# A change to a kernel

A Trainium2 kernel in raw Bass. Each change is traced through the code before it is run; then its result is given, and at the end why.

## The inputs

From the reference program:

~~~python
kernel_name = 'mk_decoder_preln_d1_seqx_r8_60bef1'
~~~

The reference program's inputs, by name, type and shape:

~~~text
x: float32 [4, 256, 256]
fside_BxS2xS2_0: float32 [4, 256, 256]
ctx_1024: float32 [4, 256, 128]
L0_attn_conv_w: float32 [256, 1, 4]
L0_attn_conv_b: float32 [256]
L0_attn_xproj_w: float32 [160, 256]
L0_attn_dtproj_w: float32 [256, 128]
L0_attn_dtproj_b: float32 [256]
L0_attn_A_log: float32 [256, 16]
L0_attn_D_skip: float32 [256]
L0_ffn_w_gate_up: float32 [1408, 256]
L0_ffn_w_down: float32 [256, 704]
~~~

## The kernel

This version passes the check below. Parts that the changes do not touch are left out, as marked.

~~~python
from contextlib import ExitStack
import concourse.bass as bass
from concourse import mybir
F32 = mybir.dt.float32
BF16 = mybir.dt.bfloat16
ALU = mybir.AluOpType
ACT = mybir.ActivationFunctionType
AX = mybir.AxisListType
P = 128
MAGIC = 1.5 * 2 ** 23
QMAX = 127.0
LN_EPS = 1e-5
XEPS = 1e-6
FEPS = 1e-8
def decoder_layer(nc, x, w_in_t, w_out_t, channel, xproj_t, dtproj_t,
                  w_gate_up, w_down, out, bc_dram):
    NB, T, D = x.shape
    JT, H = T // P, D // P
    I = w_out_t.shape[1]
    R = dtproj_t.shape[0]
    NS = (xproj_t.shape[1] - R) // 2
    TAPS = channel.shape[1] - NS - 3
# ... lines 23 to 32 left out
    with ExitStack() as ctx:
        def sb(name, shape, dt=F32):
            return ctx.enter_context(nc.sbuf_tensor(name, shape, dt))
        def psum(name, shape):
            return ctx.enter_context(nc.psum_tensor(name, shape, F32))
        def sem(name):
            return ctx.enter_context(nc.semaphore(name))
        x_sb = sb("x_sb", [P, NB, JT, D])
# ... lines 41 to 50 left out
        ident = sb("ident", [P, P])
# ... lines 52 to 54 left out
        cdiag = sb("cdiag", [P, H, TAPS + 1, P])
        xn_t = sb("xn_t", [P, H, PAD + T])
        u_t = sb("u_t", [P, NB, H, T])
# ... lines 58 to 62 left out
        delta = sb("delta", [P, NB, H, T])
        du = sb("du", [P, NB, H, T])
        decay = sb("decay", [P, 4, H, SPS, T])
        bc = sb("bc", [P, 4, 2, SPS * T])
# ... lines 67 to 73 stand in the diff
        ve = [sb(f"ve{k}", [P, JT]) for k in range(3)]
        rstd = [sb(f"rstd{k}", [P, JT]) for k in range(3)]
        y2 = sb("y2", [P, JT, D])
        ax = sb("ax", [P, H])
        raw1 = sb("raw1", [P, NB, H])
        raw2 = sb("raw2", [P, NB])
        wmax = sb("wmax", [P, NB * (H + 1)])
# ... lines 81 to 123 left out
        q3 = sb("q3", [P, JT, D])
# ... lines 125 to 128 left out
        hs = sb("hs", [P, JT])
        rh = sb("rh", [P, JT])
        rk = sb("rk", [P, JT])
# ... lines 132 to 138 stand in the diff
        Qf = Q[:].rearrange("p k n -> p (k n)")
        def turned_bank(b):
            return Q[:, 2 * (b % 2)] if b else pA[:, 0]
        def conv_bank(b):
            return Q[:, 2 * (b % 2) + 1] if b else pA[:, 1]
        ld = {k: sem(f"ld_{k}") for k in
              ("x0", "x", "par", "proj", "w1", "w2", "fs", "ctx")}
        names = (
            "constants diag_ready0 diag_ready1 decay_zero qpad_zero A_exp A_ready "
            "wmax_ready raw_pre raw_ready w1_max w1_scale w1_rec w1_even w1_odd w2_round w1_turned w1_out w2_turned w2_out "
            "wsb_turned wsb_out "
            "st0 mv0 nm0 ve0 rstd0 xn_ready xn_turned xn_out conv0 conv_mm u_ready bc_mm dt_out "
# ... lines 151 to 157 stand in the diff
            "rsm2_ready as_ready ds_ready ad_back ad_max sc2_ready rc2_ready q2_ready q2_turned "
            "adq_ready dbc_mm dbc_ready o_mm t1_ready x2_ready "
# ... lines 160 to 163 left out
        S = {k: sem(k) for k in names}
        def turn(pe, dst, src):
            return pe.transpose(dst, src, ident[:])
        def wait_u(engine, b):
            if b:
                engine.wait_ge(S["u_ready"], H * b)
            else:
                engine.wait_ge(S["conv0"], H * TAPS)
# ... lines 172 to 174 left out
        def _(sp):
            xr = x.rearrange("b (j p) d -> p b j d", p=P)
            sp.dma_start(x_sb[:, 0], xr[:, 0]).then_inc(ld["x0"], 16)
# ... lines 178 to 180 left out
            for b in range(1, NB):
                sp.dma_start(x_sb[:, b], xr[:, b]).then_inc(ld["x"], 16)
# ... lines 183 to 197 left out
            for j in range(JT):
                sp.wait_ge(S[f"stored{j}"], 16 * NB)
        @block.gpsimd
        def _(pool):
            def constants():
                pool.memset(mhalf[:], -0.5).then_inc(S["constants"], 1)
                pool.memset(half[:], 0.5).then_inc(S["constants"], 1)
                pool.memset(ident[:], 0.0).then_inc(S["constants"], 1)
# ... lines 206 to 214 left out
            def diagonals(h):
                pool.wait_ge(ld["par"], 16)
                pool.wait_ge(S["constants"], 4)
                for k in range(TAPS + 1):
                    by = cw[:, h, k:k + 1] if k < TAPS else dsk[:, h:h + 1]
                    pool.tensor_scalar(cdiag[:, h, k], ident[:], by, 1.0, ALU.mult, ALU.mult).then_inc(S[f"diag_ready{h}"], 1)
            def var_eps(k, b):
# ... lines 222 to 224 left out
                pool.tensor_scalar(ve[k][:], mv[k][:, :, 1], LN_EPS, None, ALU.add).then_inc(S[f"ve{k}"], 1)
            def neg_mean(k, b):
# ... lines 227 to 230 left out
            def normalise(k, dst, src, b):
                pool.wait_ge(S[f"rstd{k}"], b + 1)
                pool.wait_ge(S[f"nm{k}"], b + 1)
                pool.tensor_scalar(dst[:, 1], src[:, 1], nm[k][:], rstd[k][:, 1:2], ALU.add, ALU.mult).then_inc(S[READ_RSTD[k]], 1)
# ... lines 235 to 238 left out
            def norm2(b):
                if b > 0:
                    pool.wait_ge(S["y2_turned"], b)
                normalise(1, y2, x_sb[:, b], b)
            def norm3(b):
# ... lines 244 to 247 left out
            def rsqrt(k, b):
# ... lines 249 to 254 left out
            def prep_du(b):
                pool.wait_ge(S["delta_ready"], b + 1)
                wait_u(pool, b)
                pool.tensor_tensor(du[:, b], delta[:, b], u_t[:, b], ALU.mult).then_inc(S["du_ready"], 1)
# ... lines 259 to 270 left out
            def smooth1(b):
                pool.wait_ge(S["rat_ready"], b + 1)
                pool.tensor_tensor(sq[:], rat[:], half[:], ALU.pow).then_inc(S["sq_ready"], 1)
            def floor1(b):
                pool.wait_ge(S["sq_ready"], b + 1)
                pool.tensor_scalar(sm[:], sq[:], XEPS, None, ALU.max).then_inc(S["sm_ready"], 1)
            def smooth2(b):
                pool.wait_ge(S["rat2_ready"], b + 1)
                pool.tensor_tensor(sq2[:], rat2[:], half[:, 0:1], ALU.pow).then_inc(S["sq2_ready"], 1)
            def floor2(b):
                pool.wait_ge(S["sq2_ready"], b + 1)
                pool.tensor_scalar(sm2[:], sq2[:], XEPS, None, ALU.max).then_inc(S["sm2_ready"], 1)
            def residual2(b):
                pool.wait_ge(S["t1_ready"], JT * (b + 1))
                pool.tensor_tensor(x_sb[:, b], x_sb[:, b], t1[:], ALU.add).then_inc(S["x2_ready"], 1)
            def gated3(b, j, c):
                pool.wait_ge(S["gf_ready"], 4 * b + 2 * j + c + 1)
                up = gf[:, j, 1, c * CH:(c + 1) * CH]
                pool.tensor_tensor(up, up, gf[:, j, 0, c * CH:(c + 1) * CH], ALU.mult).then_inc(S["gated_ready"], 1)
            def final(b, j):
                pool.wait_ge(S["t2_ready"], JT * b + j + 1)
                pool.tensor_tensor(x_sb[:, b, j], x_sb[:, b, j], t2[:, j], ALU.add).then_inc(S["o_ready"], 1)
# ... lines 293 to 297 left out
            drive_step(1, 3); drive_step(1, 4); var_eps(1, 0); neg_mean(1, 0); rsqrt(1, 0); drive_step(1, 5)
            norm2(0); drive_step(1, 6); drive_step(1, 7); smooth1(0); prep_du(2); floor1(0); drive_step(2, 0)
            drive_step(2, 1); drive_step(2, 2); prep_du(3); drive_step(2, 3); drive_step(2, 4); drive_step(2, 5)
            drive_step(2, 6); var_eps(1, 1); neg_mean(1, 1); rsqrt(1, 1); drive_step(2, 7); norm2(1)
            drive_step(3, 0); drive_step(3, 1); drive_step(3, 2); smooth2(0); smooth1(1); floor2(0); floor1(1)
            drive_step(3, 3); drive_step(3, 4); drive_step(3, 5); drive_step(3, 6); drive_step(3, 7); residual2(0)
            neg_mean(2, 0); var_eps(2, 0); rsqrt(2, 0); norm3(0); var_eps(1, 2); neg_mean(1, 2); rsqrt(1, 2)
# ... lines 305 to 315 stand in the diff
            act.activation(negA[:], par[:, :, TAPS + 3:], ACT.Exp).then_inc(S["A_exp"], 1)
            def diagonals(h):
                act.wait_ge(ld["par"], 16)
                act.wait_ge(S["constants"], 4)
                for k in range(TAPS + 1):
                    by = cw[:, h, k:k + 1] if k < TAPS else dsk[:, h:h + 1]
                    act.activation(cdiag[:, h, k], ident[:], ACT.Copy, scale=by).then_inc(S[f"diag_ready{h}"], 1)
            def prep_out(b):
# ... lines 324 to 326 left out
                else:
                    act.wait_ge(S["conv0"], H * TAPS)
                    if b > 1:
                        act.wait_ge(S["conv_mm"], H * (b - 1))
                act.activation(xn_t[:, :, PAD:PAD + T], turned_bank(b).rearrange("p (h t) -> p h t", h=H),
                               ACT.Copy).then_inc(S["xn_out"], 1)
            def prep_u(b, h):
                act.wait_ge(S["conv_mm"], H * b)
                act.activation(u_t[:, b, h], conv_bank(b)[:, h * T:(h + 1) * T], ACT.Identity, bias=cb[:, h:h + 1])\
                   .then_inc(S["u_ready"], 1)
            def prep_dt(b):
# ... lines 338 to 340 left out
                act.activation(dt_t[:], conv_bank(b)[:, 0:T], ACT.Copy).then_inc(S["dt_out"], 1)
            def store_bc(b):
                act.wait_ge(S["bc_out"], b + 1)
                act.dma_start(bc_dram[b], bc_rows[:]).then_inc(S["bc_stored"], 16)
            def store_out(b, j):
                act.wait_ge(S["o_ready"], JT * b + j + 1)
                act.dma_start(out[b, j * P:(j + 1) * P], x_sb[:, b, j]).then_inc(S[f"stored{j}"], 16)
            def prep_abs(b):
# ... lines 349 to 354 left out
            def prep_exp(b):
# ... lines 356 to 359 left out
            def prep_ln(b):
                act.wait_ge(S["z_exp_ready"], NB if b == NB - 2 else b + 1)
                act.activation(z_ln[:, b % 2], z_ln[:, b % 2], ACT.Ln, bias=1.0).then_inc(S["z_ln_ready"], 1)
            def decay_step(b, s):
# ... lines 364 to 371 left out
                for h in range(H):
                    for n in range(SPS):
# ... lines 374 to 384 stand in the diff
                    act.wait_ge(S["x_back"], b)
                act.activation(xs_t[:, h], pA[:, 1, h * T:(h + 1) * T], ACT.Copy, scale=rsm[:, h:h + 1]).then_inc(S["xs_ready"], 1)
            def quant1w(b):
# ... lines 388 to 390 left out
                for k in range(2):
                    act.activation(q1[:, 2 + k], pA[:, 1, k * D:(k + 1) * D], ACT.Copy, scale=rc1[:, 2 + k:3 + k], bias=MAGIC)\
                       .then_inc(S["q1w"], 1)
            def quant1x(b):
# ... lines 395 to 400 left out
            def unmagic1x(b):
                act.wait_ge(S["q1x_turned"], b + 1)
                act.activation(xq_t[:].rearrange("p h t -> p (h t)"), pA[:, 0], ACT.Copy, bias=-MAGIC).then_inc(S["xq_ready"], 1)
            def unmagic1w(b):
                act.wait_ge(S["q1w_turned"], b + 1)
                act.activation(wq_t[:].rearrange("p h t -> p (h t)"), pA[:, 1], ACT.Copy, bias=-MAGIC).then_inc(S["wq_ready"], 1)
            def out_xbc(b):
# ... lines 408 to 410 left out
                act.activation(xbc[:], pA[:, 0, 0:T], ACT.Copy).then_inc(S["xbc_ready"], 1)
            def tanh1(b):
                act.wait_ge(S["gu_ready"], 2 * b + 1)
                act.activation(th[:], gu[:, 0], ACT.Tanh, scale=0.5).then_inc(S["th_ready"], 1)
            def quant2(b):
# ... lines 416 to 419 left out
            def unmagic2(b):
                act.wait_ge(S["q2_turned"], b + 1)
                act.activation(adq[:].rearrange("p k t -> p (k t)"), pX[:], ACT.Copy, bias=-MAGIC).then_inc(S["adq_ready"], 1)
            def out_dbc(b):
# ... lines 424 to 426 left out
                act.activation(dbc[:], pX[:, 0:D], ACT.Copy).then_inc(S["dbc_ready"], 1)
            def unmagic3(b):
# ... lines 429 to 431 left out
                act.activation(x3q_t[:].rearrange("p h t -> p (h t)"), Q[:, 0], ACT.Copy, bias=-MAGIC).then_inc(S["x3q_ready"], 1)
            def scale_w(b, h):
# ... lines 434 to 437 left out
                act.activation(ws_t[:, h], fs_t[:, b, h], ACT.Copy, scale=sm[:, h:h + 1]).then_inc(S["ws_ready"], 1)
            def scale_ctx(b):
# ... lines 440 to 443 left out
                act.activation(ds_t[:], ctx_t[:, b], ACT.Copy, scale=sm2[:]).then_inc(S["ds_ready"], 1)
            def quant3(b):
# ... lines 446 to 449 left out
                act.activation(q3[:, 0], y3[:, 0], ACT.Copy, scale=rc3[:, 0:1], bias=MAGIC).then_inc(S["q3a_ready"], 1)
            def quant4(b, j):
# ... lines 452 to 454 left out
                act.activation(qf[:, j, 0:F], tf[:, j], ACT.Copy, scale=rk[:, j:j + 1], bias=MAGIC).then_inc(S["qf_ready"], 1)
            def smooth_a(b):
                act.wait_ge(S["rsm2_ready"], b + 1)
                act.activation(a_t[:], a_t[:], ACT.Copy, scale=rsm2[:]).then_inc(S["as_ready"], 1)
            def tanh3(b, j):
                act.wait_ge(S["gf_ready"], 4 * b + 2 * j + 2)
                act.wait_ge(S["hx_ready"], b + 1)
                act.activation(tf[:, j], gf[:, j, 0], ACT.Tanh, scale=hx[:, b, j:j + 1]).then_inc(S["tf_ready"], 1)
            def unmagic4(b, j):
                act.wait_ge(S["qf_turned"], JT * b + j + 1)
                act.activation(hq_t[:, j].rearrange("p c t -> p (c t)"), Qf[:, j * 1024:j * 1024 + FC * P], ACT.Copy,
                               bias=-MAGIC).then_inc(S["hq_ready"], 1)
            def round_w1(c):
                act.wait_ge(S["w1_rec"], 1)
                act.activation(w1[:, c], w1[:, c], ACT.Copy, scale=w1r[:, c:c + 1], bias=MAGIC).then_inc(S["w1_even"], 1)
            def w1_group(h, k):
# ... lines 471 to 475 left out
            def w2_group(h):
                act.wait_ge(S["w2_turned"], h + 1)
                act.activation(w2q_t[:, :, h * P:(h + 1) * P], Qf[:, (1 - h) * 1024:(1 - h) * 1024 + FC * P].rearrange("p (c o) -> p c o", c=FC),
                               ACT.Copy, bias=-MAGIC).then_inc(S["w2_out"], 1)
            def out_ws1(k):
                act.wait_ge(S["wsb_turned"], k + 1)
                n = min(FC, FO - FC * k) * P
                act.activation(ws1[:].rearrange("p g f -> p (g f)")[:, FC * P * k:FC * P * k + n], Qf[:, (1 - k) * 1024:(1 - k) * 1024 + n], ACT.Copy)\
                   .then_inc(S["wsb_out"], 1)
            def out_ws2():
                act.wait_ge(S["wsb_turned"], 3)
# ... lines 487 to 516 stand in the diff
                pe.wait_ge(S["z_abs_ready"], H * (b + 1))
                pe.wait_ge(S["z_pos_ready"], H * (b + 1))
                pe.wait_ge(S["bc_out"], b + 1)
# ... lines 520 to 528 left out
            def prep_conv(b):
# ... lines 530 to 533 left out
                for h in range(H):
                    if b == 1:
                        pe.wait_ge(S[f"diag_ready{h}"], TAPS + 1)
# ... lines 537 to 540 left out
            def prep_dt(b):
# ... lines 542 to 546 left out
            def prep_bc(b):
                wait_u(pe, b)
                pe.wait_ge(ld["proj"], 16 * 2)
                for h in range(H):
                    ins = pe.matmul(turned_bank(b)[0:E, 0:T], xbc_t[:, h], u_t[:, b, h], start=(h == 0), stop=(h == H - 1))
                ins.then_inc(S["bc_mm"], 1)
            def prep_pre(b):
                pe.wait_ge(S["dt_out"], b + 1)
                for h in range(H):
                    ins = pe.matmul(conv_bank(b)[:, h * T:(h + 1) * T], dtp_t[:, h * P:(h + 1) * P], dt_t[:], start=True, stop=True)
                ins.then_inc(S["pre_mm"], 1)
            def sum_step(b, s):
# ... lines 559 to 587 stand in the diff
                ins.then_inc(S["y2_turned"], 1)
            def back1w(b):
                pe.wait_ge(S["ws_ready"], H * (b + 1))
                pe.wait_ge(S["xs_ready"], H * (b + 1))
                for j in range(JT):
                    for h in range(H):
                        ins = turn(pe, pA[:, 1, j * D + h * P:j * D + (h + 1) * P], ws_t[:, h, j * P:(j + 1) * P])
# ... lines 595 to 601 stand in the diff
                ins.then_inc(S["x_back"], 1)
            def turn_q1w(b):
                pe.wait_ge(S["q1w"], 2 * (b + 1))
                for h in range(H):
                    for j in range(JT):
                        ins = turn(pe, pA[:, 1, h * T + j * P:h * T + (j + 1) * P], q1[:, 2 + j, h * P:(h + 1) * P])
                ins.then_inc(S["q1w_turned"], 1)
            def turn_q1x(b):
# ... lines 610 to 614 left out
            def mm_xbc(b):
# ... lines 616 to 620 left out
            def mm1(b):
# ... lines 622 to 628 left out
            def back2(b):
# ... lines 630 to 638 left out
            def turn_q2(b):
# ... lines 640 to 643 left out
            def mm_dbc(b):
# ... lines 645 to 649 left out
            def mm2(b):
# ... lines 651 to 654 left out
            def turn_q3(b):
# ... lines 656 to 665 left out
            def mm3(b, j, c):
# ... lines 667 to 679 left out
            def turn_qf(b, j):
# ... lines 681 to 685 left out
            def mm4(b, j):
# ... lines 687 to 691 left out
            def turn_w1(h, k):
# ... lines 693 to 702 left out
            def turn_w2(h):
# ... lines 704 to 709 left out
            def mm_ws1(k):
                pe.wait_ge(S["w1_scale"], 1)
                pe.wait_ge(S["w2_out"], k + 1)
                for c in range(FC * k, min(FC * (k + 1), FO)):
                    o = (1 - k) * 1024 + (c - FC * k) * P
                    ins = pe.matmul(Qf[:, o:o + P], w1s[:, c:c + 1].to_broadcast([P, P]), ident[:], start=True, stop=True)
                ins.then_inc(S["wsb_turned"], 1)
            def mm_ws2():
                pe.wait_ge(S["wsb_out"], 1)
                for h in range(H):
                    ins = pe.matmul(Q[:, 2, h * P:(h + 1) * P], w1s[:, FO + h:FO + h + 1].to_broadcast([P, P]), ident[:], start=True, stop=True)
# ... lines 721 to 744 stand in the diff
                for j in range(JT):
                    dve.bn_stats(st[k][:, j], src[:, j]).then_inc(S[f"st{k}"], 1)
# ... lines 747 to 758 left out
            def prep_stats(b):
                if b == 0:
                    dve.wait_ge(ld["x0"], 16)
                else:
                    dve.wait_ge(ld["x"], 16 * (NB - 1))
# ... lines 764 to 780 left out
            def prep_bc(b):
# ... lines 782 to 785 left out
            def prep_relu(b):
# ... lines 787 to 792 left out
            def prep_delta(b):
                dve.wait_ge(S["z_ln_ready"], b + 1)
                dve.wait_ge(S["z_pos_ready"], H * (b + 1))
                dve.tensor_tensor(delta[:, b], z_ln[:, b % 2], z_pos[:, b % 2], ALU.add).then_inc(S["delta_ready"], 1)
            def du_first():
                dve.wait_ge(S["delta_ready"], 1)
                dve.tensor_tensor(du[:, 0], delta[:, 0], u_t[:, 0], ALU.mult).then_inc(S["du0"], 1)
            def scan(b, s):
# ... lines 801 to 806 left out
                dve.tensor_tensor_scan(hid[:, r].rearrange("p h n t -> p (h n t)"),
                                       decay[:, s % 4].rearrange("p h n t -> p (h n t)"),
                                       drive[:, r].rearrange("p h n t -> p (h n t)"),
                                       0.0, ALU.mult, ALU.add).then_inc(S["scanned"], 1)
            def weigh(b, s):
# ... lines 812 to 814 left out
                if g >= 2:
                    dve.wait_ge(S["summed"], g - 1)
# ... lines 817 to 824 stand in the diff
            def norm2(b):
                if b > 0:
                    dve.wait_ge(S["y2_turned"], b)
                normalise(1, y2, x_sb[:, b], b)
            def amax_x(b):
                dve.wait_ge(S["y2_turned"], b + 1)
                abs_max(ax[:], pA[:, 1].rearrange("p (h t) -> p h t", h=H), "ax_ready")
            def ratio_x(b):
                dve.wait_ge(S["ax_ready"], b + 1)
                dve.wait_ge(S["raw_ready"], 2)
                dve.scalar_tensor_tensor(rat[:], ax[:], XEPS, raw1[:, b], ALU.max, ALU.mult).then_inc(S["rat_ready"], 1)
            def inv_smooth1(b):
# ... lines 837 to 840 left out
            def max_w(b):
                dve.wait_ge(S["w_back"], b + 1)
                abs_max(am1[:, 2:4], pA[:, 1].rearrange("p (j d) -> p j d", j=2), "w_max")
            def scale_w1(b):
                dve.wait_ge(S["w_max"], b + 1)
                dve.tensor_scalar(sc1[:, 2:4], am1[:, 2:4], XEPS, 1.0 / QMAX, ALU.max, ALU.mult).then_inc(S["sc1w_ready"], 1)
            def inv_w1(b):
# ... lines 848 to 851 left out
            def max_x(b):
                dve.wait_ge(S["x_back"], b + 1)
                abs_max(am1[:, 0:2], pA[:, 0].rearrange("p (j d) -> p j d", j=2), "x_max")
            def scale_x1(b):
# ... lines 856 to 859 left out
            def inv_x1(b):
# ... lines 861 to 864 left out
            def gate_up1(b):
                dve.wait_ge(S["h_mm"], b + 1)
                dve.wait_ge(S["xbc_ready"], b + 1)
# ... lines 868 to 872 left out
            def gate1(b):
                dve.wait_ge(S["th_ready"], b + 1)
                dve.scalar_tensor_tensor(th[:], th[:], 1.0, gu[:, 0], ALU.add, ALU.mult).then_inc(S["a1_ready"], 1)
            def up1(b):
# ... lines 877 to 880 left out
            def amax_a(b):
                dve.wait_ge(S["a_ready"], b + 1)
                abs_max(ax2[:], a_t[:], "ax2_ready")
            def ratio_a(b):
                dve.wait_ge(S["ax2_ready"], b + 1)
                dve.scalar_tensor_tensor(rat2[:], ax2[:], XEPS, raw2[:, b:b + 1], ALU.max, ALU.mult).then_inc(S["rat2_ready"], 1)
            def inv_smooth2(b):
                dve.wait_ge(S["sm2_ready"], b + 1)
                dve.reciprocal(rsm2[:], sm2[:]).then_inc(S["rsm2_ready"], 1)
            def max_ad(b):
                dve.wait_ge(S["ad_back"], b + 1)
                abs_max(am2[:], pX[:].rearrange("p (k i) -> p k i", k=4), "ad_max")
            def scale_ad(b):
# ... lines 894 to 897 left out
            def inv_ad(b):
# ... lines 899 to 902 left out
            def expert_out(b):
# ... lines 904 to 910 left out
            def stats3(b):
                dve.wait_ge(S["x2_ready"], b + 1)
                stats(2, x_sb[:, b], b)
            def norm3(b):
# ... lines 915 to 918 left out
            def max3(b):
                dve.wait_ge(S["y3_ready"], JT * (b + 1))
                abs_max(am3[:], y3[:], "am3_ready")
            def scale3(b):
                dve.wait_ge(S["am3_ready"], b + 1)
                dve.tensor_scalar(sc3[:], am3[:], 1.0 / QMAX, FEPS, ALU.mult, ALU.max).then_inc(S["sc3_ready"], 1)
            def inv3(b):
# ... lines 926 to 930 left out
            def quant3(b):
# ... lines 932 to 934 left out
                dve.tensor_scalar(q3[:, 1], y3[:, 1], rc3[:, 1:2], MAGIC, ALU.mult, ALU.add).then_inc(S["q3b_ready"], 1)
            def gate_up3(b, j, c):
# ... lines 937 to 939 left out
            def open3(b, j):
                dve.wait_ge(S["tf_ready"], JT * b + j + 1)
                dve.wait_ge(S["gated_ready"], 4 * b + 2 * j + 2)
                dve.scalar_tensor_tensor(tf[:, j], tf[:, j], 1.0, gf[:, j, 1], ALU.add, ALU.mult).then_inc(S["pf_ready"], 1)
            def max4(b, j):
                dve.wait_ge(S["pf_ready"], JT * b + j + 1)
                abs_max(am4[:, j:j + 1], tf[:, j], "am4_ready")
            def scale4(b, j):
# ... lines 948 to 950 left out
            def inv4(b, j):
                dve.wait_ge(S["hs_ready"], JT * b + j + 1)
                dve.reciprocal(rh[:, j:j + 1], hs[:, j:j + 1]).then_inc(S["rh_ready"], 1)
            def factor4(b, j):
                dve.wait_ge(S["rh_ready"], JT * b + j + 1)
                dve.tensor_tensor(rk[:, j:j + 1], rh[:, j:j + 1], k3[:, b, j:j + 1], ALU.mult).then_inc(S["rk_ready"], 1)
            def down(b, j):
# ... lines 958 to 960 left out
                dve.scalar_tensor_tensor(t2[:, j], Q[:, 2 * j, 0:D], hs[:, j:j + 1], ws2[:], ALU.mult, ALU.mult).then_inc(S["t2_ready"], 1)
# ... lines 962 to 967 left out
            def wmax_inv():
                dve.wait_ge(S["wmax_ready"], NB + 2)
                dve.tensor_scalar(wmax[:], wmax[:], XEPS, None, ALU.max).then_inc(S["raw_pre"], 1)
                dve.wait_ge(S["raw_pre"], 1)
                dve.reciprocal(raw1[:].rearrange("p b h -> p (b h)"), wmax[:, 0:NB * H]).then_inc(S["raw_ready"], 1)
                dve.reciprocal(raw2[:], wmax[:, NB * H:]).then_inc(S["raw_ready"], 1)
# ... lines 974 to 985 left out
            def round_w1(c):
                dve.wait_ge(S["w1_rec"], 1)
                dve.tensor_scalar(w1[:, c], w1[:, c], w1r[:, c:c + 1], MAGIC, ALU.mult, ALU.add).then_inc(S["w1_odd"], 1)
            def round_w2(h):
                dve.wait_ge(S["w1_rec"], 1)
                dve.wait_ge(S["qpad_zero"], 1)
                dve.tensor_scalar(w2[:, h, 0:F], w2[:, h, 0:F], w1r[:, FO + h:FO + h + 1], MAGIC, ALU.mult, ALU.add).then_inc(S["w2_round"], 1)
# ... lines 993 to 996 left out
            prep_stats(2); max_w1(1); prep_bc(0); max_w1(2); max_w1(3); prep_norm(2); max_w2(0); wmax_in(0)
            prep_relu(0); wmax_in(1); prep_stats(3); wmax_in(2); max_w2(1); wmax_in(3); prep_delta(0); scale_w12()
            du_first(); wmax_ctx(0); round_w1(1); wmax_ctx(1); round_w1(3); wmax_inv(); round_w2(0); prep_norm(3)
            round_w2(1); scan(0, 0); prep_bc(1); weigh(0, 0); scan(0, 1); round_w1(5); weigh(0, 1); scan(0, 2)
            round_w1(7); weigh(0, 2); scan(0, 3); prep_relu(1); weigh(0, 3); scan(0, 4); round_w1(9); weigh(0, 4)
            scan(0, 5); prep_delta(1); scan(0, 6); weigh(0, 5); weigh(0, 6); scan(0, 7); weigh(0, 7); scan(1, 0)
            prep_bc(2); weigh(1, 0); scan(1, 1); weigh(1, 1); scan(1, 2); residual1(0); prep_bc(3); stats2(0)
            weigh(1, 2); scan(1, 3); scan(1, 4); weigh(1, 3); norm2(0); weigh(1, 4); scan(1, 5); prep_relu(2)
            weigh(1, 5); amax_x(0); scan(1, 6); ratio_x(0); prep_delta(2); weigh(1, 6); scan(1, 7); inv_smooth1(0)
            prep_relu(3); weigh(1, 7); scan(2, 0); max_x(0); weigh(2, 0); scale_x1(0); scan(2, 1); inv_x1(0)
            prep_delta(3); weigh(2, 1); max_w(0); scan(2, 2); scale_w1(0); weigh(2, 2); inv_w1(0); scan(2, 3)
            weigh(2, 3); scan(2, 4); residual1(1); weigh(2, 4); scan(2, 5); stats2(1); weigh(2, 5); scan(2, 6)
# ... lines 1009 to 1034 stand in the diff
    (NB, T, _), E = shapes["x"], shapes["xproj_t"][1] - shapes["dtproj_t"][0]
    bc_dram = nc.dram_tensor("bc_dram", (NB, E, T), F32, kind="Internal").ap()
    decoder_layer(nc, *aps.values(), out, bc_dram)
# ... lines 1038 to 1059 left out
~~~

## The check

Each version is built for the chip and then run in the instruction-level simulator with its race detector on. The run must end, and the outputs must be finite and agree with the reference within bounds. A version can fail by a data race, a semaphore race, a deadlock, NaN or inf, wrong values, a read of memory that it has not written, or a refusal by the build. The simulator fills memory that was never written with NaN and refuses most reads of bytes that still belong to an earlier tile.

## Change 1, to the kernel above

~~~diff
--- before.py
+++ after.py
@@ -67,7 +67,6 @@
         drive = sb("drive", [P, 2, H, SPS, T])
         hid = sb("hid", [P, 2, H, SPS, T])
         prod = sb("prod", [P, 2, H, SPS, T])
-        y_sb = sb("y_sb", [P, H, T])
         st = [sb(f"st{k}", [P, JT, 6]) for k in range(3)]
         mv = [sb(f"mv{k}", [P, JT, 2]) for k in range(3)]
         nm = [sb(f"nm{k}", [P, 1]) for k in range(3)]
@@ -132,7 +131,7 @@
         qf = w2[:]
         hq_t = sb("hq_t", [P, JT, FC, P], BF16)
         t2 = sb("t2", [P, JT, D])
-        pY = psum("pY", [P, H, T])
+        pY = psum("pY", [P, JT, D])
         pX = psum("pX", [P, 512])
         pA = psum("pA", [P, 2, 512])
         Q = psum("Q", [P, 4, 512])
@@ -151,7 +150,7 @@
             "bc_out bc_stored bc_load0 bc_load1 bc_load2 bc_load3 dt_mm pre_mm z_abs_ready z_exp_ready z_ln_ready z_pos_ready delta_ready "
             "du_ready du0 "
             "decay_ready drive_ready scanned weighed summed "
-            "y_skip y_ready y_turned x1_ready st1 mv1 nm1 ve1 rstd1 y2_ready y2_turned ax_ready rat_ready "
+            "y_skip x1_ready st1 mv1 nm1 ve1 rstd1 y2_ready y2_turned ax_ready rat_ready "
             "sq_ready sm_ready rsm_ready xs_ready ws_ready x_back w_back x_max w_max sc1x_ready sc1w_ready "
             "rc1x_ready rc1w_ready q1x q1w q1x_turned q1w_turned xq_ready wq_ready xbc_mm xbc_ready h_mm "
             "gu_ready th_ready a1_ready a_ready ax2_ready rat2_ready sq2_ready sm2_ready "
@@ -305,11 +304,11 @@
             norm2(2); smooth2(1); floor2(1); smooth1(2); floor1(2); gated3(0, 0, 0); gated3(0, 0, 1)
             gated3(0, 1, 0); gated3(0, 1, 1); residual2(1); var_eps(2, 1); neg_mean(2, 1); rsqrt(2, 1); norm3(1)
             var_eps(1, 3); neg_mean(1, 3); rsqrt(1, 3); norm2(3); final(0, 0); smooth2(2); floor2(2); smooth1(3)
-            final(0, 1); floor1(3); gated3(1, 0, 0); gated3(1, 0, 1); gated3(1, 1, 0); gated3(1, 1, 1); residual2(2)
-            var_eps(2, 2); neg_mean(2, 2); rsqrt(2, 2); norm3(2); final(1, 0); smooth2(3); floor2(3); final(1, 1)
-            gated3(2, 0, 0); gated3(2, 0, 1); gated3(2, 1, 0); gated3(2, 1, 1); residual2(3); var_eps(2, 3)
-            neg_mean(2, 3); rsqrt(2, 3); norm3(3); final(2, 0); final(2, 1); gated3(3, 0, 0); gated3(3, 0, 1)
-            gated3(3, 1, 0); gated3(3, 1, 1); final(3, 0); final(3, 1)
+            final(0, 1); floor1(3); gated3(1, 0, 0); gated3(1, 0, 1); gated3(1, 1, 0); gated3(1, 1, 1)
+            residual2(2); var_eps(2, 2); neg_mean(2, 2); rsqrt(2, 2); norm3(2); final(1, 0); smooth2(3); floor2(3)
+            final(1, 1); gated3(2, 0, 0); gated3(2, 0, 1); gated3(2, 1, 0); gated3(2, 1, 1); residual2(3)
+            var_eps(2, 3); neg_mean(2, 3); rsqrt(2, 3); norm3(3); final(2, 0); final(2, 1); gated3(3, 0, 0)
+            gated3(3, 0, 1); gated3(3, 1, 0); gated3(3, 1, 1); final(3, 0); final(3, 1)
         @block.scalar
         def _(act):
             act.wait_ge(ld["par"], 16)
@@ -374,11 +373,6 @@
                         k = SPS * s + n
                         act.activation(decay[:, r, h, n, 1:T], delta[:, b, h, 1:T], ACT.Exp,
                                        scale=negA[:, h, k:k + 1]).then_inc(S["decay_ready"], 1)
-            def out_y(b):
-                act.wait_ge(S["y_skip"], b + 1)
-                if b > 0:
-                    act.wait_ge(S["y_turned"], b)
-                act.activation(y_sb[:], pY[:], ACT.Copy).then_inc(S["y_ready"], 1)
             def scale_x(b, h):
                 act.wait_ge(S["rsm_ready"], b + 1)
                 if b > 0:
@@ -487,30 +481,31 @@
                 act.activation(ws2[:], Q[:, 2, 0:D], ACT.Copy).then_inc(S["wsb_out"], 1)
             diagonals(0); prep_out(0); prep_dt(0); prep_out(1); prep_abs(0); prep_exp(0); prep_ln(0); prep_u(1, 0)
             prep_out(2); prep_u(1, 1); decay_step(0, 0); round_w1(0); decay_step(0, 1); round_w1(2)
-            decay_step(0, 2); prep_out(3); prep_dt(1); decay_step(0, 3); store_bc(1); round_w1(4); decay_step(0, 4)
-            prep_abs(1); decay_step(0, 5); prep_exp(1); decay_step(0, 6); prep_ln(1); decay_step(0, 7); round_w1(6)
-            decay_step(1, 0); round_w1(8); prep_u(2, 0); round_w1(10); prep_u(2, 1); decay_step(1, 1); prep_u(3, 0)
-            decay_step(1, 2); prep_u(3, 1); decay_step(1, 3); out_y(0); store_bc(2); prep_dt(2); decay_step(1, 4)
-            decay_step(1, 5); store_bc(3); decay_step(1, 6); prep_dt(3); prep_abs(2); decay_step(1, 7); prep_exp(2)
-            prep_abs(3); prep_exp(3); prep_ln(2); prep_ln(3); decay_step(2, 0); scale_x(0, 0); scale_w(0, 0)
-            scale_x(0, 1); scale_w(0, 1); decay_step(2, 1); w1_group(0, 0); decay_step(2, 2); out_y(1); quant1x(0)
-            decay_step(2, 3); w1_group(0, 1); unmagic1x(0); decay_step(2, 4); out_xbc(0); quant1w(0); w1_group(0, 2)
-            decay_step(2, 5); w1_group(1, 0); decay_step(2, 6); w2_group(0); decay_step(2, 7); w1_group(1, 1)
-            unmagic1w(0); out_ws1(0); w1_group(1, 2); decay_step(3, 0); w2_group(1); tanh1(0); decay_step(3, 1)
-            decay_step(3, 2); out_ws1(1); decay_step(3, 3); out_ws2(); out_y(2); decay_step(3, 4); scale_ctx(0)
-            scale_w(1, 0); decay_step(3, 5); scale_x(1, 0); smooth_a(0); scale_x(1, 1); decay_step(3, 6)
-            scale_w(1, 1); decay_step(3, 7); quant2(0); quant1x(1); unmagic1x(1); unmagic2(0); quant1w(1)
-            out_xbc(1); out_dbc(0); unmagic1w(1); tanh1(1); out_y(3); quant3(0); unmagic3(0); scale_ctx(1)
-            smooth_a(1); scale_w(2, 0); scale_x(2, 0); scale_w(2, 1); scale_x(2, 1); quant2(1); tanh3(0, 0)
-            unmagic2(1); out_dbc(1); tanh3(0, 1); quant1x(2); quant1w(2); unmagic1x(2); unmagic1w(2); out_xbc(2)
-            quant4(0, 0); tanh1(2); unmagic4(0, 0); quant4(0, 1); unmagic4(0, 1); quant3(1); store_out(0, 0)
-            scale_ctx(2); smooth_a(2); unmagic3(1); store_out(0, 1); scale_w(3, 0); scale_w(3, 1); scale_x(3, 0)
-            scale_x(3, 1); tanh3(1, 0); quant2(2); unmagic2(2); quant1x(3); out_dbc(2); quant1w(3); tanh3(1, 1)
-            unmagic1x(3); unmagic1w(3); quant4(1, 0); out_xbc(3); unmagic4(1, 0); tanh1(3); quant4(1, 1)
-            unmagic4(1, 1); store_out(1, 0); quant3(2); scale_ctx(3); smooth_a(3); unmagic3(2); store_out(1, 1)
-            tanh3(2, 0); quant2(3); tanh3(2, 1); unmagic2(3); out_dbc(3); quant4(2, 0); quant4(2, 1); unmagic4(2, 0)
-            unmagic4(2, 1); quant3(3); store_out(2, 0); unmagic3(3); store_out(2, 1); tanh3(3, 0); tanh3(3, 1)
-            quant4(3, 0); quant4(3, 1); unmagic4(3, 0); unmagic4(3, 1); store_out(3, 0); store_out(3, 1)
+            decay_step(0, 2); prep_out(3); prep_dt(1); decay_step(0, 3); store_bc(1); round_w1(4)
+            decay_step(0, 4); prep_abs(1); decay_step(0, 5); prep_exp(1); decay_step(0, 6); prep_ln(1)
+            decay_step(0, 7); round_w1(6); decay_step(1, 0); round_w1(8); prep_u(2, 0); round_w1(10); prep_u(2, 1)
+            decay_step(1, 1); prep_u(3, 0); decay_step(1, 2); prep_u(3, 1); decay_step(1, 3); store_bc(2)
+            prep_dt(2); decay_step(1, 4); decay_step(1, 5); store_bc(3); decay_step(1, 6); prep_dt(3); prep_abs(2)
+            decay_step(1, 7); prep_exp(2); prep_abs(3); prep_exp(3); prep_ln(2); prep_ln(3); decay_step(2, 0)
+            scale_x(0, 0); scale_w(0, 0); scale_x(0, 1); scale_w(0, 1); decay_step(2, 1); w1_group(0, 0)
+            decay_step(2, 2); quant1x(0); decay_step(2, 3); w1_group(0, 1); unmagic1x(0); decay_step(2, 4)
+            out_xbc(0); quant1w(0); w1_group(0, 2); decay_step(2, 5); w1_group(1, 0); decay_step(2, 6)
+            w2_group(0); decay_step(2, 7); w1_group(1, 1); unmagic1w(0); out_ws1(0); w1_group(1, 2)
+            decay_step(3, 0); w2_group(1); tanh1(0); decay_step(3, 1); decay_step(3, 2); out_ws1(1)
+            decay_step(3, 3); out_ws2(); decay_step(3, 4); scale_ctx(0); scale_w(1, 0); decay_step(3, 5)
+            scale_x(1, 0); smooth_a(0); scale_x(1, 1); decay_step(3, 6); scale_w(1, 1); decay_step(3, 7)
+            quant2(0); quant1x(1); unmagic1x(1); unmagic2(0); quant1w(1); out_xbc(1); out_dbc(0); unmagic1w(1)
+            tanh1(1); quant3(0); unmagic3(0); scale_ctx(1); smooth_a(1); scale_w(2, 0); scale_x(2, 0)
+            scale_w(2, 1); scale_x(2, 1); quant2(1); tanh3(0, 0); unmagic2(1); out_dbc(1); tanh3(0, 1); quant1x(2)
+            quant1w(2); unmagic1x(2); unmagic1w(2); out_xbc(2); quant4(0, 0); tanh1(2); unmagic4(0, 0)
+            quant4(0, 1); unmagic4(0, 1); quant3(1); store_out(0, 0); scale_ctx(2); smooth_a(2); unmagic3(1)
+            store_out(0, 1); scale_w(3, 0); scale_w(3, 1); scale_x(3, 0); scale_x(3, 1); tanh3(1, 0); quant2(2)
+            unmagic2(2); quant1x(3); out_dbc(2); quant1w(3); tanh3(1, 1); unmagic1x(3); unmagic1w(3); quant4(1, 0)
+            out_xbc(3); unmagic4(1, 0); tanh1(3); quant4(1, 1); unmagic4(1, 1); store_out(1, 0); quant3(2)
+            scale_ctx(3); smooth_a(3); unmagic3(2); store_out(1, 1); tanh3(2, 0); quant2(3); tanh3(2, 1)
+            unmagic2(3); out_dbc(3); quant4(2, 0); quant4(2, 1); unmagic4(2, 0); unmagic4(2, 1); quant3(3)
+            store_out(2, 0); unmagic3(3); store_out(2, 1); tanh3(3, 0); tanh3(3, 1); quant4(3, 0); quant4(3, 1)
+            unmagic4(3, 0); unmagic4(3, 1); store_out(3, 0); store_out(3, 1)
         @block.tensor
         def _(pe):
             def prep_banks_free(b):
@@ -559,29 +554,25 @@
                 g = STEPS * b + s
                 pe.wait_ge(S["weighed"], g + 1)
                 if s == 0 and b > 0:
-                    pe.wait_ge(S["y_ready"], b)
+                    pe.wait_ge(S["x1_ready"], b)
                 for n in range(SPS):
-                    ins = pe.matmul(pY[:], ident[:], prod[:, s % 2, :, n, :], start=(s == 0 and n == 0),
-                                    stop=False, skip_group_check=True)
+                    for h in range(H):
+                        for j in range(JT):
+                            ins = pe.matmul(pY[:, j, h * P:(h + 1) * P], prod[:, s % 2, h, n, j * P:(j + 1) * P], ident[:],
+                                            start=(s + n + h + j == 0), stop=False, is_transpose=True, skip_group_check=True)
                 ins.then_inc(S["summed"], 1)
             def skip_y(b):
                 for h in range(H):
-                    ins = pe.matmul(pY[:, h], cdiag[:, h, TAPS], u_t[:, b, h], start=False, stop=(h == H - 1), skip_group_check=True)
+                    for j in range(JT):
+                        ins = pe.matmul(pY[:, j, h * P:(h + 1) * P], u_t[:, b, h, j * P:(j + 1) * P], cdiag[:, h, TAPS],
+                                        start=False, stop=(h == H - 1), skip_group_check=True)
                 ins.then_inc(S["y_skip"], 1)
-            def turn_y(b):
-                pe.wait_ge(S["y_ready"], b + 1)
-                if b > 0:
-                    pe.wait_ge(S["xbc_ready"], b)
-                else:
-                    prep_banks_free(0)
-                for j in range(JT):
-                    for h in range(H):
-                        ins = turn(pe, pA[:, 0, j * D + h * P:j * D + (h + 1) * P], y_sb[:, h, j * P:(j + 1) * P])
-                ins.then_inc(S["y_turned"], 1)
             def turn_y2(b):
                 pe.wait_ge(S["y2_ready"], JT * (b + 1))
                 if b > 0:
                     pe.wait_ge(S["gu_ready"], 2 * b)
+                else:
+                    prep_banks_free(NB - 1)
                 for h in range(H):
                     for j in range(JT):
                         ins = turn(pe, pA[:, 1, h * T + j * P:h * T + (j + 1) * P], y2[:, j, h * P:(h + 1) * P])
@@ -595,7 +586,10 @@
                 ins.then_inc(S["w_back"], 1)
             def back1x(b):
                 pe.wait_ge(S["xs_ready"], H * (b + 1))
-                pe.wait_ge(S["x1_ready"], b + 1)
+                if b > 0:
+                    pe.wait_ge(S["xbc_ready"], b)
+                else:
+                    prep_banks_free(NB - 1)
                 for j in range(JT):
                     for h in range(H):
                         ins = turn(pe, pA[:, 0, j * D + h * P:j * D + (h + 1) * P], xs_t[:, h, j * P:(j + 1) * P])
@@ -721,24 +715,24 @@
                 ins.then_inc(S["wsb_turned"], 1)
             prep_turn(0); prep_bc(0); prep_dt(0); prep_turn(1); prep_pre(0); prep_conv(1); prep_turn(2)
             prep_conv(2); prep_bc(1); prep_dt(1); prep_turn(3); sum_step(0, 0); prep_pre(1); sum_step(0, 1)
-            sum_step(0, 2); prep_conv(3); sum_step(0, 3); sum_step(0, 4); sum_step(0, 5); sum_step(0, 6); prep_bc(2)
-            sum_step(0, 7); prep_dt(2); skip_y(0); prep_bc(3); prep_dt(3); turn_y(0); sum_step(1, 0); prep_pre(2)
-            sum_step(1, 1); sum_step(1, 2); prep_pre(3); sum_step(1, 3); turn_y2(0); sum_step(1, 4); sum_step(1, 5)
-            sum_step(1, 6); turn_w1(0, 0); turn_w1(0, 1); back1x(0); sum_step(1, 7); turn_w1(0, 2); skip_y(1)
-            turn_w1(1, 0); back1w(0); turn_w1(1, 1); sum_step(2, 0); turn_q1x(0); sum_step(2, 1); mm_xbc(0)
-            sum_step(2, 2); turn_w1(1, 2); turn_y(1); sum_step(2, 3); turn_w2(0); turn_q1w(0); sum_step(2, 4)
+            sum_step(0, 2); prep_conv(3); sum_step(0, 3); sum_step(0, 4); sum_step(0, 5); sum_step(0, 6)
+            prep_bc(2); sum_step(0, 7); prep_dt(2); skip_y(0); prep_bc(3); prep_dt(3); sum_step(1, 0); prep_pre(2)
+            sum_step(1, 1); sum_step(1, 2); prep_pre(3); sum_step(1, 3); turn_y2(0); sum_step(1, 4)
+            sum_step(1, 5); sum_step(1, 6); turn_w1(0, 0); turn_w1(0, 1); back1x(0); sum_step(1, 7); turn_w1(0, 2)
+            skip_y(1); turn_w1(1, 0); back1w(0); turn_w1(1, 1); sum_step(2, 0); turn_q1x(0); sum_step(2, 1)
+            mm_xbc(0); sum_step(2, 2); turn_w1(1, 2); sum_step(2, 3); turn_w2(0); turn_q1w(0); sum_step(2, 4)
             mm_ws1(0); sum_step(2, 5); mm1(0); turn_w2(1); sum_step(2, 6); turn_y2(1); mm_ws1(1); sum_step(2, 7)
-            mm_ws2(); skip_y(2); sum_step(3, 0); sum_step(3, 1); sum_step(3, 2); back2(0); back1x(1); sum_step(3, 3)
-            back1w(1); sum_step(3, 4); turn_q1x(1); turn_q2(0); mm_xbc(1); mm_dbc(0); sum_step(3, 5); mm2(0)
-            turn_y(2); turn_q1w(1); sum_step(3, 6); mm1(1); sum_step(3, 7); skip_y(3); turn_y2(2); turn_q3(0)
-            mm3(0, 0, 0); back2(1); mm3(0, 0, 1); back1w(2); back1x(2); mm3(0, 1, 0); turn_q2(1); mm3(0, 1, 1)
-            mm_dbc(1); mm2(1); turn_q1x(2); turn_q1w(2); mm_xbc(2); mm1(2); turn_y(3); turn_qf(0, 0); mm4(0, 0)
+            mm_ws2(); skip_y(2); sum_step(3, 0); sum_step(3, 1); sum_step(3, 2); back2(0); back1x(1)
+            sum_step(3, 3); back1w(1); sum_step(3, 4); turn_q1x(1); turn_q2(0); mm_xbc(1); mm_dbc(0)
+            sum_step(3, 5); mm2(0); turn_q1w(1); sum_step(3, 6); mm1(1); sum_step(3, 7); skip_y(3); turn_y2(2)
+            turn_q3(0); mm3(0, 0, 0); back2(1); mm3(0, 0, 1); back1w(2); back1x(2); mm3(0, 1, 0); turn_q2(1)
+            mm3(0, 1, 1); mm_dbc(1); mm2(1); turn_q1x(2); turn_q1w(2); mm_xbc(2); mm1(2); turn_qf(0, 0); mm4(0, 0)
             turn_qf(0, 1); turn_y2(3); mm4(0, 1); turn_q3(1); back2(2); mm3(1, 0, 0); mm3(1, 0, 1); mm3(1, 1, 0)
             back1x(3); back1w(3); mm3(1, 1, 1); turn_q2(2); mm_dbc(2); turn_q1x(3); mm2(2); turn_q1w(3); mm_xbc(3)
             mm1(3); turn_qf(1, 0); mm4(1, 0); turn_qf(1, 1); mm4(1, 1); turn_q3(2); back2(3); mm3(2, 0, 0)
             mm3(2, 0, 1); mm3(2, 1, 0); mm3(2, 1, 1); turn_q2(3); mm_dbc(3); mm2(3); turn_qf(2, 0); turn_qf(2, 1)
-            mm4(2, 0); mm4(2, 1); turn_q3(3); mm3(3, 0, 0); mm3(3, 0, 1); mm3(3, 1, 0); mm3(3, 1, 1); turn_qf(3, 0)
-            turn_qf(3, 1); mm4(3, 0); mm4(3, 1)
+            mm4(2, 0); mm4(2, 1); turn_q3(3); mm3(3, 0, 0); mm3(3, 0, 1); mm3(3, 1, 0); mm3(3, 1, 1)
+            turn_qf(3, 0); turn_qf(3, 1); mm4(3, 0); mm4(3, 1)
         @block.vector
         def _(dve):
             def stats(k, src, b):
@@ -817,8 +811,8 @@
                 dve.tensor_tensor(prod[:, r].rearrange("p h n t -> p h (n t)"), hid[:, r].rearrange("p h n t -> p h (n t)"),
                                   bc[:, g % 4, 1].unsqueeze(1).to_broadcast([P, H, SPS * T]), ALU.mult).then_inc(S["weighed"], 1)
             def residual1(b):
-                dve.wait_ge(S["y_turned"], b + 1)
-                dve.tensor_tensor(x_sb[:, b], x_sb[:, b], pA[:, 0].rearrange("p (j d) -> p j d", j=JT), ALU.add).then_inc(S["x1_ready"], 1)
+                dve.wait_ge(S["y_skip"], b + 1)
+                dve.tensor_tensor(x_sb[:, b], x_sb[:, b], pY[:], ALU.add).then_inc(S["x1_ready"], 1)
             def stats2(b):
                 dve.wait_ge(S["x1_ready"], b + 1)
                 stats(1, x_sb[:, b], b)
@@ -1009,26 +1003,27 @@
             norm2(1); weigh(2, 6); gate_up1(0); scan(2, 7); weigh(2, 7); gate1(0); amax_x(1); up1(0); scan(3, 0)
             amax_a(0); scan(3, 1); ratio_a(0); weigh(3, 0); ratio_x(1); weigh(3, 1); scan(3, 2); inv_smooth2(0)
             inv_smooth1(1); weigh(3, 2); scan(3, 3); weigh(3, 3); max_ad(0); scan(3, 4); scale_ad(0); max_x(1)
-            inv_ad(0); weigh(3, 4); scale_x1(1); max_w(1); inv_x1(1); scan(3, 5); scale_w1(1); scan(3, 6); inv_w1(1)
-            weigh(3, 5); weigh(3, 6); scan(3, 7); expert_out(0); residual1(2); weigh(3, 7); stats3(0); gate_up1(1)
-            stats2(2); norm3(0); gate1(1); max3(0); up1(1); scale3(0); norm2(2); inv3(0); amax_a(1); quant3(0)
-            ratio_a(1); amax_x(2); ratio_x(2); inv_smooth2(1); inv_smooth1(2); gate_up3(0, 0, 0); max_ad(1)
-            scale_ad(1); inv_ad(1); gate_up3(0, 0, 1); max_w(2); max_x(2); gate_up3(0, 1, 0); scale_x1(2)
-            scale_w1(2); gate_up3(0, 1, 1); inv_x1(2); inv_w1(2); open3(0, 0); expert_out(1); max4(0, 0)
-            open3(0, 1); scale4(0, 0); max4(0, 1); inv4(0, 0); stats3(1); scale4(0, 1); factor4(0, 0); gate_up1(2)
-            inv4(0, 1); residual1(3); norm3(1); stats2(3); gate1(2); factor4(0, 1); max3(1); up1(2); norm2(3)
-            down(0, 0); amax_a(2); scale3(1); ratio_a(2); inv3(1); amax_x(3); quant3(1); ratio_x(3); inv_smooth2(2)
-            down(0, 1); max_ad(2); inv_smooth1(3); gate_up3(1, 0, 0); scale_ad(2); gate_up3(1, 0, 1); inv_ad(2)
-            gate_up3(1, 1, 0); max_x(3); max_w(3); scale_x1(3); open3(1, 0); inv_x1(3); scale_w1(3); max4(1, 0)
-            inv_w1(3); gate_up3(1, 1, 1); scale4(1, 0); expert_out(2); inv4(1, 0); open3(1, 1); factor4(1, 0)
-            max4(1, 1); stats3(2); scale4(1, 1); gate_up1(3); inv4(1, 1); factor4(1, 1); norm3(2); gate1(3)
-            down(1, 0); up1(3); max3(2); amax_a(3); scale3(2); ratio_a(3); inv3(2); quant3(2); down(1, 1)
-            inv_smooth2(3); max_ad(3); gate_up3(2, 0, 0); scale_ad(3); gate_up3(2, 0, 1); inv_ad(3)
-            gate_up3(2, 1, 0); gate_up3(2, 1, 1); open3(2, 0); max4(2, 0); open3(2, 1); scale4(2, 0); max4(2, 1)
-            inv4(2, 0); expert_out(3); factor4(2, 0); scale4(2, 1); inv4(2, 1); factor4(2, 1); stats3(3); norm3(3)
-            max3(3); scale3(3); inv3(3); down(2, 0); quant3(3); down(2, 1); gate_up3(3, 0, 0); gate_up3(3, 0, 1)
-            gate_up3(3, 1, 0); gate_up3(3, 1, 1); open3(3, 0); max4(3, 0); open3(3, 1); scale4(3, 0); max4(3, 1)
-            inv4(3, 0); scale4(3, 1); factor4(3, 0); inv4(3, 1); factor4(3, 1); down(3, 0); down(3, 1)
+            inv_ad(0); weigh(3, 4); scale_x1(1); max_w(1); inv_x1(1); scan(3, 5); scale_w1(1); scan(3, 6)
+            inv_w1(1); weigh(3, 5); weigh(3, 6); scan(3, 7); expert_out(0); residual1(2); weigh(3, 7); stats3(0)
+            gate_up1(1); stats2(2); norm3(0); gate1(1); max3(0); up1(1); scale3(0); norm2(2); inv3(0); amax_a(1)
+            quant3(0); ratio_a(1); amax_x(2); ratio_x(2); inv_smooth2(1); inv_smooth1(2); gate_up3(0, 0, 0)
+            max_ad(1); scale_ad(1); inv_ad(1); gate_up3(0, 0, 1); max_w(2); max_x(2); gate_up3(0, 1, 0)
+            scale_x1(2); scale_w1(2); gate_up3(0, 1, 1); inv_x1(2); inv_w1(2); open3(0, 0); expert_out(1)
+            max4(0, 0); open3(0, 1); scale4(0, 0); max4(0, 1); inv4(0, 0); stats3(1); scale4(0, 1); factor4(0, 0)
+            gate_up1(2); inv4(0, 1); residual1(3); norm3(1); stats2(3); gate1(2); factor4(0, 1); max3(1); up1(2)
+            norm2(3); down(0, 0); amax_a(2); scale3(1); ratio_a(2); inv3(1); amax_x(3); quant3(1); ratio_x(3)
+            inv_smooth2(2); down(0, 1); max_ad(2); inv_smooth1(3); gate_up3(1, 0, 0); scale_ad(2)
+            gate_up3(1, 0, 1); inv_ad(2); gate_up3(1, 1, 0); max_x(3); max_w(3); scale_x1(3); open3(1, 0)
+            inv_x1(3); scale_w1(3); max4(1, 0); inv_w1(3); gate_up3(1, 1, 1); scale4(1, 0); expert_out(2)
+            inv4(1, 0); open3(1, 1); factor4(1, 0); max4(1, 1); stats3(2); scale4(1, 1); gate_up1(3); inv4(1, 1)
+            factor4(1, 1); norm3(2); gate1(3); down(1, 0); up1(3); max3(2); amax_a(3); scale3(2); ratio_a(3)
+            inv3(2); quant3(2); down(1, 1); inv_smooth2(3); max_ad(3); gate_up3(2, 0, 0); scale_ad(3)
+            gate_up3(2, 0, 1); inv_ad(3); gate_up3(2, 1, 0); gate_up3(2, 1, 1); open3(2, 0); max4(2, 0)
+            open3(2, 1); scale4(2, 0); max4(2, 1); inv4(2, 0); expert_out(3); factor4(2, 0); scale4(2, 1)
+            inv4(2, 1); factor4(2, 1); stats3(3); norm3(3); max3(3); scale3(3); inv3(3); down(2, 0); quant3(3)
+            down(2, 1); gate_up3(3, 0, 0); gate_up3(3, 0, 1); gate_up3(3, 1, 0); gate_up3(3, 1, 1); open3(3, 0)
+            max4(3, 0); open3(3, 1); scale4(3, 0); max4(3, 1); inv4(3, 0); scale4(3, 1); factor4(3, 0); inv4(3, 1)
+            factor4(3, 1); down(3, 0); down(3, 1)
 def build(nc, shapes):
     aps = {name: nc.dram_tensor(name, shape, F32, kind="ExternalInput").ap() for name, shape in shapes.items()}
     out = nc.dram_tensor("out", shapes["x"], F32, kind="ExternalOutput").ap()
~~~

### Trace

1. Hunks in order.
 - `y_sb` is removed.
 - `pY` goes from `[P, H, T]` to `[P, JT, D]` in PSUM.
 - `y_ready` and `y_turned` are dropped from the semaphore names.
 - The GpSimd call list is only re-wrapped.
 - ScalarE loses `out_y` and its four calls.
 - `sum_step` becomes transposing matmuls into `pY[:, j, h * P:(h + 1) * P]`, and its slot wait becomes `x1_ready`.
 - `skip_y` swaps its operands.
 - `turn_y` is removed.
 - `turn_y2(0)` and `back1x(0)` gain `prep_banks_free(NB - 1)`. `back1x(b)` for b > 0 waits on `xbc_ready` in place of `x1_ready`.
 - `residual1` reads `pY` after `y_skip`.
 - The PE list loses its `turn_y` calls, and the DVE list is re-wrapped.

2. Shapes. The calls show four batches (b = 0..3), so NB = 4. The views fit JT = 2 and H = 2, with T = D = 256: `pA[:, 0]` has 512 columns and is viewed as `(h t)` and as `(j d)`. The old `pY` held 2×256 fp32, which is 2048 bytes. The new one holds the same, one bank. Each new output is 128 columns at `j * 256 + h * 128`. No space question arises.

3. Arithmetic of `sum_step`. The stationary operand is `prod[:, s % 2, h, n, j * P:(j + 1) * P]`, [128 channels, 128 times], and the moving operand is `ident`. A matmul gives `lhsT.T @ rhs`, so the output is [time, channel], which is the layout of `x_sb[:, b]`. `skip_y` gives `u.T @ cdiag`, which is u[d,t]·dsk[d] at [t,d]. The orientation is right.

4. Do the flags lose a partial sum? `start=(s + n + h + j == 0)` is true once per batch, on the first matmul of the bank. The Trainium skill's PSUM page says a first matmul clears the written-bits of the whole 2 KiB bank on the quadrants written, here all four. The other three column blocks then find clear bits and overwrite; n = 1 and later add. That is the page's idiom for groups on disjoint columns. The page denies accumulation to transposes of 1- and 2-byte elements and says an fp32 transpose did set its bits. It does not expressly state that an fp32 transpose adds, so that point remains a small uncertainty.

5. `pY` reuse. `residual1(b)` waits `y_skip >= b + 1`, which `skip_y(b)` increments on its last matmul; matmuls complete in order. `sum_step(b, 0)` waits `x1_ready >= b`, the increment carried by `residual1(b - 1)`. At b = 1 the wait is 1, and at b = 3 it is 3. Writer and reader of the bank are ordered both ways. VectorE takes one input from PSUM and one from SBUF, which is legal.

6. Could that wait alone block? PE reaches `sum_step(1, 0)` after `skip_y(0)`, and DVE reaches `residual1(0)` after `scan(1, 1); weigh(1, 1); scan(1, 2)`. `weigh(1, 0)` has g = 8 and waits `summed >= 7`; `weigh(1, 1)` has g = 9 and waits `summed >= 8`. Both counts come from batch 0, whose steps give 8 in all. So `residual1(0)` is reached, `x1_ready` becomes 1, and PE proceeds to `sum_step(1, 0)`.

7. The removed waits. `turn_y(0)` carried `prep_banks_free(0)` for `pA`. The banks chosen by `turned_bank(b)` and `conv_bank(b)` are in `pA` only for b = 0. The replacements ask for `NB - 1`, a stronger condition. Is that condition reachable at the place where PE waits for it?

8. The body of `prep_banks_free(3)` begins with three waits: `z_abs_ready >= H * 4 = 8`, `z_pos_ready >= 8` and `bc_out >= 4`. It is first called in `turn_y2(0)`, which stands on PE between `sum_step(1, 3)` and `sum_step(1, 4)`. The call precedes the turns, and `y2_turned` is incremented on the last turn.

9. Who brings `z_pos_ready` to 8? `prep_delta(b)` waits `z_pos_ready >= H * (b + 1)`, so each batch contributes H = 2. The DVE function for that positive part is `prep_relu(b)`. Its body is left out, so the increment line itself is not visible; the name and the place before each `prep_delta(b)` point to it. The fourth batch would come from `prep_relu(3)`.

10. DVE order: `norm2(0); weigh(1, 4); scan(1, 5); prep_relu(2); weigh(1, 5); amax_x(0); scan(1, 6); ratio_x(0); prep_delta(2); weigh(1, 6); scan(1, 7); inv_smooth1(0)`, and then `prep_relu(3)`. `amax_x(0)` begins with `dve.wait_ge(S["y2_turned"], 1)`. The queue is in order, so `prep_relu(3)` cannot start before `amax_x(0)` passes.

11. The cycle closes. PE in `turn_y2(0)` waits for `z_pos_ready` 8, having at most 6 from batches 0 to 2. DVE in `amax_x(0)` waits for `y2_turned` 1, which only `turn_y2(0)` gives. Even `weigh(1, 5)`, g = 13, needs `summed >= 12`, exactly what PE has given after `sum_step(1, 3)`, so DVE does get to `amax_x(0)` and stops there.

12. Could another engine relieve it? ScalarE's `prep_abs(3)` follows `decay_step(1, 7)`; it may supply `z_abs_ready`. `bc_out` reaches 4 from `prep_bc(3)`, which is earlier on DVE. Neither advances `z_pos_ready`. The printed GpSimd functions increment no `z_pos_ready`. With the former argument 0, the count needed was 2, long since met.

13. Remaining places. In `back1x(b)`, `xbc_ready >= b` covers the read of `pA[:, 0]` by `out_xbc(b - 1)`. `back1x(0)` would repeat the wait already blocked earlier. Dropping `x1_ready` there leaves no reader of `pA[:, 0]` in `residual1`.

14. Weighing. The transposing accumulation is an open numeric question, but it could only show at the end of a run. The circular wait between `turn_y2(0)` and `amax_x(0)` holds on every schedule and is met first. The only unseen link is the increment in `prep_relu`. The forecast is a deadlock.

Verdict before the run: it deadlocks (chance of passing: 7 in 100).

### Result

The version deadlocked.

~~~text
DeadlockException: Deadlock detected!
simulate(): machine quiescent with 7 timeline(s) still parked — deadlock:
  Core 0: DVE waits for PE, PE waits for DVE.
  Core 0: DVE is stuck at I-2364 (TensorReduce, kernel.py:752): y2_turned (Sem171) is 0 and must be >= 1. PE I-1380 (Matmult, kernel.py:165) would add 1, but comes 4 instructions after I-1376, where PE is stuck; 3 more instructions would add to it.
  Core 0: PE is stuck at I-1376 (EventSemaphore, just before kernel.py:165): z_pos_ready (Sem154) is 6 and must be >= 8. DVE I-2386 (TensorScalarPtr, kernel.py:785) would add 1, but comes 13 instructions after I-2364, where DVE is stuck; 1 more instruction would add to it.
  Core 0: PL is stuck at I-336 (TensorTensor, kernel.py:272): rat_ready (Sem173) is 0 and must be >= 1. DVE I-2371 (TensorScalarPtr, kernel.py:829) would add 1, but comes 4 instructions after I-2364, where DVE is stuck; 3 more instructions would add to it.
  Core 0: SP is stuck at I-132 (DMACopy, kernel.py:195): weighed (Sem161) is 14 and must be >= 15. DVE I-2377 (TensorTensor, kernel.py:811) would add 1, but comes 8 instructions after I-2364, where DVE is stuck; 17 more instructions would add to it.
  Core 0: ACT is stuck at I-769 (EventSemaphore, just before kernel.py:374): delta_ready (Sem155) is 2 and must be >= 3. DVE I-2374 (TensorTensor, kernel.py:790) would add 1, but comes 6 instructions after I-2364, where DVE is stuck; 1 more instruction would add to it.
~~~

## Trying a fix

Steps 8 to 11 found it: PE in `turn_y2(0)` has `z_pos_ready` 6 of 8, DVE in `amax_x(0)` has `y2_turned` 0 of 1. `back1x(0)` repeats the argument. Step 6 checked batch 1 only; `residual1(1)` and `residual1(2)` stand behind weighs that need the next batch's sums.

~~~diff
--- before.py
+++ after.py
@@ -573,5 +573,5 @@
                     pe.wait_ge(S["gu_ready"], 2 * b)
                 else:
-                    prep_banks_free(NB - 1)
+                    prep_banks_free(0)
                 for h in range(H):
                     for j in range(JT):
@@ -590,5 +590,5 @@
                     pe.wait_ge(S["xbc_ready"], b)
                 else:
-                    prep_banks_free(NB - 1)
+                    prep_banks_free(0)
                 for j in range(JT):
                     for h in range(H):
@@ -999,11 +999,11 @@
             weigh(1, 5); amax_x(0); scan(1, 6); ratio_x(0); prep_delta(2); weigh(1, 6); scan(1, 7); inv_smooth1(0)
             prep_relu(3); weigh(1, 7); scan(2, 0); max_x(0); weigh(2, 0); scale_x1(0); scan(2, 1); inv_x1(0)
-            prep_delta(3); weigh(2, 1); max_w(0); scan(2, 2); scale_w1(0); weigh(2, 2); inv_w1(0); scan(2, 3)
-            weigh(2, 3); scan(2, 4); residual1(1); weigh(2, 4); scan(2, 5); stats2(1); weigh(2, 5); scan(2, 6)
+            prep_delta(3); weigh(2, 1); max_w(0); scan(2, 2); scale_w1(0); residual1(1); weigh(2, 2); inv_w1(0); scan(2, 3)
+            weigh(2, 3); scan(2, 4); weigh(2, 4); scan(2, 5); stats2(1); weigh(2, 5); scan(2, 6)
             norm2(1); weigh(2, 6); gate_up1(0); scan(2, 7); weigh(2, 7); gate1(0); amax_x(1); up1(0); scan(3, 0)
             amax_a(0); scan(3, 1); ratio_a(0); weigh(3, 0); ratio_x(1); weigh(3, 1); scan(3, 2); inv_smooth2(0)
-            inv_smooth1(1); weigh(3, 2); scan(3, 3); weigh(3, 3); max_ad(0); scan(3, 4); scale_ad(0); max_x(1)
+            inv_smooth1(1); residual1(2); weigh(3, 2); scan(3, 3); weigh(3, 3); max_ad(0); scan(3, 4); scale_ad(0); max_x(1)
             inv_ad(0); weigh(3, 4); scale_x1(1); max_w(1); inv_x1(1); scan(3, 5); scale_w1(1); scan(3, 6)
-            inv_w1(1); weigh(3, 5); weigh(3, 6); scan(3, 7); expert_out(0); residual1(2); weigh(3, 7); stats3(0)
+            inv_w1(1); weigh(3, 5); weigh(3, 6); scan(3, 7); expert_out(0); weigh(3, 7); stats3(0)
             gate_up1(1); stats2(2); norm3(0); gate1(1); max3(0); up1(1); scale3(0); norm2(2); inv3(0); amax_a(1)
             quant3(0); ratio_a(1); amax_x(2); ratio_x(2); inv_smooth2(1); inv_smooth1(2); gate_up3(0, 0, 0)
~~~

Only batch 0 prepares in `pA`, so argument 0 protects both banks with counts already reached. `weigh(2, 2)` needs `summed` 17 and `weigh(3, 2)` needs 25; `sum_step(2, 0)` and `sum_step(3, 0)` need `x1_ready` 2 and 3, which the moved residuals now give first. Their own `y_skip` counts look reachable. Left-out waits and the accumulation of fp32 transposes in `pY` remain the risks. Chance of passing: 74 in 100.

The patched version passed the check.

The run confirms that all four batches finish with values within bounds; nothing was run on a chip. It tests the hunks together, so neither the two moves nor the change in `back1x(0)` is proven alone. The patch cures the fault and keeps the direct sum into `pY`. On DVE `weigh(2, 2)` and `weigh(3, 2)` now stand behind residuals that wait for `y_skip`, an order that the `x1_ready` wait in `sum_step` requires. The wait in `back1x(0)` repeats one that PE has already met in `turn_y2(0)`.

## Why change 1 failed

The rule comes from the code and the message: a wait can never be met if the increment it needs is queued behind another wait that only an instruction after the first wait can meet. Before the change, `turn_y(0)` asked for batch 0 only, and batch 0 is the only one for which `turned_bank` and `conv_bank` choose `pA`.

The same rule decides the second place, which no run showed as a message. `weigh(b, 2)` has g = 8b + 2 and waits for `summed` of 8b + 1, one more than the earlier batches give. The missing one comes from `sum_step(b, 0)`, which waits for `residual1(b - 1)`. That residual must therefore stand before `weigh(b, 2)` on DVE. For b = 1 it did; for b = 2 and 3 it stood later. Before the change `sum_step` waited for `y_ready` from `out_y` on ScalarE, so `sum_step(b, 0)` did not need `residual1(b - 1)`.

A chip would hang too; the Trainium skill's page on debugging hangs lists unsatisfiable semaphore waits as a cause.

The trace in hindsight. The forecast of a deadlock was right, and steps 8 to 11 decided it. Step 9 rested on the left-out body of `prep_relu`; the message supports it with a DVE increment after the stuck instruction. Step 12 left `z_abs_ready` at "may supply"; PE is parked on the next wait, `z_pos_ready`, so that count had been met. Step 6 holds for `sum_step(1, 0)`, but steps 5 and 6 did not ask whether the same wait can be met for batches 2 and 3, where the printed DVE order closes another cycle. Step 4's doubt about adding by fp32 transposes is settled for the simulator: the patched version keeps `is_transpose=True` in `sum_step` and passes. A chip's behaviour there is not run.

To carry over. When a bank-free wait is moved to another call and its batch argument is raised, find where the last needed increment stands in the other engine's in-order list, and whether that engine first waits, directly or through another engine, for something that comes after the wait. When a wait is moved to another engine's semaphore, repeat that search for each batch, since a hand-written order may differ from one batch to the next.
